# A change to a kernel

A Trainium2 kernel in Tile for eight cores. Each change is traced through the code before it is run; then its result is given, and at the end why.

## The inputs

From the reference program:

~~~python
kernel_name = 'mk_macaron_d2_jaxref_r8_6435d7'
~~~

The reference program's inputs, by name, type and shape, before any split over the cores:

~~~text
L0_attn_x: bfloat16 [8, 256, 128]
L0_attn_Wq: bfloat16 [4, 128, 128]
L0_attn_bq: bfloat16 [4, 128]
L0_attn_Wk: bfloat16 [4, 128, 128]
L0_attn_bk: bfloat16 [4, 128]
L0_attn_Wv: bfloat16 [4, 128, 128]
L0_attn_bv: bfloat16 [4, 128]
L0_attn_Wo: bfloat16 [4, 128, 128]
L0_attn_bo: bfloat16 [4, 128]
L0_attn_ln1_s: bfloat16 [4, 128]
L0_attn_ln1_b: bfloat16 [4, 128]
L0_attn_W1: bfloat16 [4, 128, 512]
L0_attn_b1: bfloat16 [4, 512]
L0_attn_W2: bfloat16 [4, 512, 128]
L0_attn_b2: bfloat16 [4, 128]
L0_attn_ln2_s: bfloat16 [4, 128]
L0_attn_ln2_b: bfloat16 [4, 128]
L0_ffn_router_w: bfloat16 [8, 128]
L0_ffn_experts_bias: bfloat16 [8]
L0_ffn_w1: bfloat16 [8, 128, 256]
L0_ffn_w3: bfloat16 [8, 128, 256]
L0_ffn_w2: bfloat16 [8, 256, 128]
L0_ffn_sw1: bfloat16 [1, 128, 256]
L0_ffn_sw3: bfloat16 [1, 128, 256]
L0_ffn_sw2: bfloat16 [1, 256, 128]
L1_attn_W_attn: bfloat16 [128, 384]
L1_attn_b_attn: bfloat16 [384]
L1_attn_W_proj: bfloat16 [128, 128]
L1_attn_b_proj: bfloat16 [128]
L1_ffn_gate_w: bfloat16 [8, 128]
L1_ffn_w1: bfloat16 [8, 128, 512]
L1_ffn_w2: bfloat16 [8, 512, 128]
~~~

## The kernel

This version passes the check below. Parts that the changes do not touch are left out, as marked.

~~~python
import ml_dtypes
import numpy as np
import concourse.bass as bass
import concourse.tile as tile
from concourse import mybir
from concourse.kernels.custom_comms.mesh import tile_mesh_allgather_device
F32 = mybir.dt.float32
F16 = mybir.dt.float16
BF = mybir.dt.bfloat16
ACT = mybir.ActivationFunctionType
OP = mybir.AluOpType
AX = mybir.AxisListType
ET = mybir.EngineType
def input_shard_spec():
    return {"L0_attn_x": (("core_a", "core_b", "hbm"), None, None)}
class K:
    def __init__(self, tc, ins, outs):
        self.tc, self.nc, self.ins, self.outs = tc, tc.nc, ins, outs
        self.n = 0
        self.nst = {1e-5: 0, 1e-6: 0}
        self.pre = {}
    def w(self, shape, dt, tag, bufs=None):
        self.n += 1
        return self.work.tile(shape, dt, tag=tag, name=f"{tag}_{self.n}", bufs=bufs)
    def p(self, shape, dt, tag):
        self.n += 1
        return self.psum.tile(shape, dt, tag="bank", name=f"{tag}_{self.n}")
    def c(self, shape, dt, name):
        return self.const.tile(shape, dt, name=name)
    def inl(self, arr, dt, name, eng=None):
        arr = np.ascontiguousarray(arr)
        t = self.c(list(arr.shape), dt, name)
        src = self.nc.inline_tensor(arr)
        (eng or self.nc.sync).dma_start(out=t[:], in_=src[:])
        return t
# ... lines 36 to 63 left out
        nc, ins = self.nc, self.ins
# ... lines 65 to 67 left out
        W1, W3, W2 = {}, {}, {}
        def ld(e0, n, names, engs):
            t1 = self.c([128, n, 256], BF, f"mw1_{e0}")
            t3 = self.c([128, n, 256], BF, f"mw3_{e0}")
            t2 = self.c([128, n, 2, 128], BF, f"mw2_{e0}")
            a, b, c = names
            s = 0 if e0 == 8 else e0
            engs[0].dma_start(out=t1[:], in_=ins[a][s:s + n].rearrange("e d h -> d e h"))
            engs[1].dma_start(out=t3[:], in_=ins[b][s:s + n].rearrange("e d h -> d e h"))
            engs[2].dma_start(out=t2[:], in_=ins[c][s:s + n].rearrange("e (c p) d -> p e c d", p=128))
            for i in range(n):
                W1[e0 + i], W3[e0 + i], W2[e0 + i] = t1[:, i], t3[:, i], t2[:, i]
# ... lines 80 to 90 left out
        nc, ins = self.nc, self.ins
# ... lines 92 to 146 left out
        self.sel = self.inl(ssrc.astype(bf), BF, "sel")
# ... lines 148 to 157 left out
    def stats(self, z, eps):
        nc = self.nc
        st = self.st[eps][:, self.nst[eps]]
        self.nst[eps] += 1
        nc.vector.bn_stats(out=st[:, 0:6], in_=z)
        mv = self.w([128, 2], F32, "mv", bufs=4)
        nc.vector.bn_aggr(out=mv[:], in_=st)
        rs = self.w([128, 1], F32, "rs", bufs=4)
        self.last_pow = nc.gpsimd.tensor_tensor(out=rs[:], in0=mv[:, 1:2], in1=self.nhalf[:], op=OP.pow)
        return mv, rs
    def ln(self, z, eps, dt, tag, bufs=4):
        mv, rs = self.stats(z, eps)
        xh = self.w([128, 128], dt, tag, bufs=bufs)
        self.nc.vector.tensor_scalar(out=xh[:], in0=z, scalar1=mv[:, 0:1], scalar2=rs[:], op0=OP.subtract, op1=OP.mult)
        return xh
    def lnT(self, x, eps, precise):
        nc = self.nc
        hi = self.w([128, 256], F16, "xhi")
        lo = self.w([128, 256], BF, "xlo") if precise else None
        sts = [self.pre.pop(c) if c in self.pre else self.bn(x[c], eps) for c in range(2)]
        mr = [self.agg(sts[c]) for c in range(2)]
        pts = []
        for c in range(2):
            xh = self.w([128, 128], F32 if precise else F16, "xhf" if precise else "xhh", bufs=4)
            nc.vector.tensor_scalar(out=xh[:], in0=x[c], scalar1=mr[c][0][:, 0:1], scalar2=mr[c][1][:], op0=OP.subtract, op1=OP.mult)
            pt = self.p([128, 128], F32 if precise else F16, "sm")
            nc.tensor.transpose(out=pt[:], in_=xh[:], identity=(self.idf if precise else self.idh)[:])
            pts.append(pt)
        for c in range(2):
            s = slice(c * 128, (c + 1) * 128)
            if precise:
                nc.scalar.copy(out=hi[:, s], in_=pts[c][:])
            elif c == 1:
                nc.vector.tensor_copy(out=hi[:, s], in_=pts[c][:])
            else:
                nc.scalar.copy(out=hi[:, s], in_=pts[c][:])
        if precise:
            for c in range(2):
                s = slice(c * 128, (c + 1) * 128)
                nc.vector.tensor_tensor(out=lo[:, s], in0=pts[c][:], in1=hi[:, s], op=OP.subtract)
        return [hi, lo] if precise else [hi]
    def mmg(self, out, pairs):
        for i, (l, r) in enumerate(pairs):
            self.nc.tensor.matmul(out, lhsT=l, rhs=r, start=(i == 0), stop=(i == len(pairs) - 1))
    def rowsT(self, src, n, tag, f32=False):
        nc = self.nc
        pt = self.p([128, n], BF, "sm")
        nc.tensor.transpose(out=pt[:], in_=src[:], identity=self.idb[0:n, 0:n])
        t = self.c([128, n], BF, tag)
        nc.vector.tensor_copy(out=t[:], in_=pt[:])
        if not f32:
            return t
        t2 = self.c([128, n], F32, tag + "f")
        nc.vector.tensor_copy(out=t2[:], in_=pt[:])
        return t, t2
    def router(self, xs):
        nc = self.nc
        pl = self.p([128, 2, 8], F32, "sm")
        for c in range(2):
            s = slice(c * 128, (c + 1) * 128)
            self.mmg(pl[:, c], [(self.ones[:, 0:128], self.ebias[:])] + [(t[:, s], self.rwT[:]) for t in xs])
        lg = self.w([128, 2, 8], F32, "lg")
        nc.vector.tensor_copy(out=lg[:], in_=pl[:])
# ... lines 221 to 223 left out
        df = self.w([128, 2, 1], F32, "df")
        nc.vector.tensor_tensor(out=df[:], in0=m8[:, :, 0:1], in1=m8[:, :, 1:2], op=OP.subtract)
        th = self.w([128, 2, 1], F32, "th")
        nc.scalar.activation(out=th[:], in_=df[:], func=ACT.Tanh, scale=0.5)
        cw = self.w([128, 9, 2], F32, "cw")
        nc.gpsimd.memset(cw[:, 8], 0.5)
        return lg, m8, th, cw
    def router2(self, r, v=None):
# ... lines 232 to 238 left out
        for c in range(2):
            c1 = self.w([128, 8], F32, "c1")
            v.tensor_scalar(out=c1[:], in0=lg[:, c], scalar1=m8[:, c, 0:1], scalar2=wa[:, c], op0=OP.is_ge, op1=OP.mult)
            c2 = self.w([128, 8], F32, "c2")
            v.tensor_scalar(out=c2[:], in0=lg[:, c], scalar1=m8[:, c, 1:2], scalar2=wb[:, c], op0=OP.is_ge, op1=OP.mult)
            v.tensor_tensor(out=cw[:, 0:8, c], in0=c1[:], in1=c2[:], op=OP.add)
        return cw
    def moe_precise(self, x):
        nc = self.nc
        xs = self.lnT(x, 1e-5, True)
        self.rwT = self.rowsT(self.rw, 8, "rwT")
        self.load_late()
        W1, W3, W2 = self.mw
        acc = list(x)
        seq = [8] + list(range(8))
        cw, hs_ = None, {}
        with self.tc.manual_schedule(engines={ET.PE, ET.DVE}):
            for n in range(11):
                if n < 9:
                    e = seq[n]
                    pg = self.p([128, 2, 256], F32, "big")
                    pu = self.p([128, 2, 256], F32, "big")
                    for pp, W in ((pg, W1), (pu, W3)):
                        for hc in range(2):
                            hs = slice(hc * 128, (hc + 1) * 128)
                            self.mmg(pp[:, hc], [(W[e][:, hs], t[:]) for t in xs])
                    sg = self.w([128, 2, 256], F32, "sg", bufs=3)
                    h32 = self.w([128, 2, 256], F32, "h32", bufs=4)
# ... lines 267 to 271 left out
                    for hv in ([slice(0, 2)] if n < 8 else [slice(0, 1), slice(1, 2)]):
                        self.last_act = nc.scalar.copy(out=hh[:, hv], in_=h32[:, hv])
                    if 1 <= n <= 7:
                        nc.gpsimd.tensor_tensor(out=hl[:], in0=h32[:], in1=hh[:], op=OP.subtract)
                    hs_[n] = (hh, hl)
                if n == 0:
                    rt, h0 = self.router(xs), (hl, h32, hh)
                if n == 1:
                    nc.vector.tensor_tensor(out=h0[0][:], in0=h0[1][:], in1=h0[2][:], op=OP.subtract)
                    cw = self.router2(rt)
                if n >= 2:
                    m = n - 2
                    e = seq[m]
                    po = self.p([128, 2, 128], F32, "sm")
                    for c in range(2):
                        s = slice(c * 128, (c + 1) * 128)
                        self.mmg(po[:, c], [(t[:, hc, s], W2[e][:, hc]) for t in hs_[m] for hc in range(2)])
                    for c in range(2):
                        na = self.w([128, 128], F32, f"acc{c}", bufs=3)
# ... lines 291 to 293 left out
                if n == 8:
                    for hv in (0, 1):
                        nc.vector.tensor_tensor(out=hl[:, hv], in0=h32[:, hv], in1=hh[:, hv], op=OP.subtract)
        return acc
    def moe_fast(self, x):
        nc = self.nc
        W1, W3, W2 = self.mw
        pacc = None
        seq = [8, 7, 0, 1, 2, 3, 4, 5, 6]
        cw, hs_, po, pd = None, {}, None, {}
        with self.tc.manual_schedule(engines={ET.PE}):
            pg0 = self.p([128, 2, 256], F32, "big")
            self.warm_after(pg0[:], 16)
            xs = self.lnT(x, 1e-5, False)
            for n in range(13):
                if n < 9:
                    e = seq[n]
                    pg = pg0 if n == 0 else self.p([128, 2, 256], F32, "big")
                    pu = self.p([128, 2, 256], F32, "big")
                    for pp, W in ((pg, W1), (pu, W3)):
                        for hc in range(2):
                            hs = slice(hc * 128, (hc + 1) * 128)
                            self.mmg(pp[:, hc], [(W[e][:, hs], xs[0][:])])
                    if n == 0:
                        cw = self.router2(self.router(xs), nc.gpsimd)
                        pacc = self.p([128, 2, 128], F32, "sm")
                    sg = self.w([128, 2, 256], F16, "sgh", bufs=3)
                    self.last_act = nc.scalar.activation(out=sg[:], in_=pg[:], func=ACT.Silu)
                    hh = self.w([128, 2, 256], F16, "hh16", bufs=4)
                    nc.vector.tensor_tensor(out=hh[:], in0=sg[:], in1=pu[:], op=OP.mult)
                    hs_[n] = hh
                m = n - 2
                if 0 <= m < 9:
                    e = seq[m]
                    if m % 2 == 0:
                        po = self.p([128, 2, 2, 128], F32, "big")
                    for c in range(2):
                        s = slice(c * 128, (c + 1) * 128)
                        self.mmg(po[:, m % 2, c], [(hs_[m][:, hc, s], W2[e][:, hc]) for hc in range(2)])
                    if m % 2 == 1 or m == 8:
                        k = m // 2
                        pd[k] = self.w([128, 2, 2, 128], F16, "prod")
                        for q in range(2 if m < 8 else 1):
                            e = seq[2 * k + q]
                            if k in (1, 3):
                                for c in range(2):
# ... lines 340 to 348 left out
    def addx(self, x, pacc):
        out = []
        for c in range(2):
            t = self.w([128, 128], F32, f"acc{c}", bufs=3)
            self.nc.vector.tensor_tensor(out=t[:], in0=pacc[:, c], in1=x[c], op=OP.add)
            self.pre[c] = self.bn(t[:], 1e-5)
            out.append(t[:])
        return out
    def preload(self, func):
        with self.tc.issue_after(self.last_act.ins):
            self.nc.scalar.preload_act_table(func)
    def mm(self, o, l, r_, st=False, sp=False):
        return self.nc.tensor.matmul(o, lhsT=l, rhs=r_, start=st, stop=sp, skip_group_check=True)
    def warm_after(self, t, n):
        with self.tc.issue_after(self.last_pe.ins):
            self.warm(t, n)
    def warm(self, t, n, cols=512):
        for _ in range(n):
            self.mm(t, self.ones[:, 0:128], self.brow[:, 0, 0:cols], st=True, sp=True)
    def br(self, i, nm, j=None):
        o, n = self.boff[nm]
        if j is not None:
            o, n = o + j * 128, 128
        return self.brow[:, i, o:o + n]
    def bn(self, z, eps):
        nc = self.nc
        st = self.st[eps][:, self.nst[eps]]
        self.nst[eps] += 1
        nc.vector.bn_stats(out=st[:, 0:6], in_=z)
        return st
    def agg(self, st):
        nc = self.nc
        mv = self.w([128, 2], F32, "mv", bufs=4)
        nc.vector.bn_aggr(out=mv[:], in_=st)
        rs = self.w([128, 1], F32, "rs", bufs=4)
        self.last_pow = nc.gpsimd.tensor_tensor(out=rs[:], in0=mv[:, 1:2], in1=self.nhalf[:], op=OP.pow)
        return mv, rs
    def xhat(self, z, mr, tag="xhf"):
        xh = self.w([128, 128], F32, tag, bufs=4)
        self.nc.vector.tensor_scalar(out=xh[:], in0=z, scalar1=mr[0][:, 0:1], scalar2=mr[1][:], op0=OP.subtract, op1=OP.mult)
        return xh
    def xhat16(self, z, mr):
        xh = self.w([128, 128], F16, "xhh", bufs=4)
        self.nc.vector.tensor_scalar(out=xh[:], in0=z, scalar1=mr[0][:, 0:1], scalar2=mr[1][:], op0=OP.subtract, op1=OP.mult)
        return xh
    def tr16(self, xh):
        pt = self.p([128, 128], F16, "sm")
        self.nc.tensor.transpose(out=pt[:], in_=xh[:], identity=self.idh[:])
        return pt
    def affine3(self, z, mr, which, i, tag):
        nc = self.nc
        y0 = self.w([128, 128], F32, "y0", bufs=2)
        nc.gpsimd.tensor_scalar(out=y0[:], in0=z[:], scalar1=mr[0][:, 0:1], scalar2=mr[1][:], op0=OP.subtract, op1=OP.mult)
        return self.affine(y0, which, i, tag)
    def tr(self, xh, n=0):
        pt = self.p([128, 512], F32, "sm")
        self.warm(pt[:], n)
        self.nc.tensor.transpose(out=pt[:, 0:128], in_=xh[:], identity=self.idf[:])
        return pt[:, 0:128]
    def split_hi(self, pt, i):
        hi = self.w([128, 128], F16, "xhi1", bufs=4)
        if i is None:
            self.nc.scalar.copy(out=hi[:], in_=pt[:])
        else:
            self.nc.scalar.mul(out=hi[:], in_=pt[:], mul=self.lncf[:, 8 + i:9 + i])
        return hi
    def split_lo(self, pt, hi, i):
        lo = self.w([128, 128], BF, "xlo1", bufs=4)
        if i is None:
            self.nc.vector.tensor_tensor(out=lo[:], in0=pt[:], in1=hi[:], op=OP.subtract)
        else:
            self.nc.vector.scalar_tensor_tensor(out=lo[:], in0=pt[:], scalar=self.lncf[:, 8 + i:9 + i], in1=hi[:], op0=OP.mult, op1=OP.subtract)
        return lo
    def affine(self, xh, which, i, tag):
        nc = self.nc
        y1 = self.w([128, 128], F32, "y1", bufs=2)
        nc.gpsimd.tensor_tensor(out=y1[:], in0=xh[:], in1=self.lnb[which + "_s"][:, i], op=OP.mult)
        y2 = self.w([128, 128], F32, tag, bufs=4)
        nc.gpsimd.tensor_tensor(out=y2[:], in0=y1[:], in1=self.lnb[which + "_b"][:, i], op=OP.add)
        return y2[:]
    def qkv_bias(self, i):
        A = []
        for c in range(2):
            tk = self.p([128, 128], F32, "big")
            tq = self.p([128, 2, 128], F32, "big")
            t = (tk[:], tq[:, 0], tq[:, 1])
            for n, nm in enumerate(("k", "q", "v")):
                self.mm(t[n], self.br(i, "b" + nm), self.ones[:, 0:128], st=(n < 2))
                if i:
                    self.mm(t[n], self.aw["W" + nm][:, i], self.lncb[:, 11 + i:12 + i].broadcast_to([128, 128]))
            A.append(t)
        return A
    def qkv(self, A, i, xp, last):
        for n, nm in enumerate(("k", "q", "v")):
            self.mm(A[n], self.aw["W" + nm][:, i], xp[:], sp=last)
    def attn(self, x0):
        with self.tc.manual_schedule(engines={ET.PE, ET.Activation, ET.DVE, ET.Pool}):
# ... lines 446 to 448 left out
            mr = [self.agg(st[0])]
            st.append(self.bn(x0[1], 1e-5))
            mr.append(self.agg(st[1]))
            self.lncb, self.lncf = self.rowsT(self.lnrow, 16, "lnc", f32=True)
            A = self.qkv_bias(0)
            xh = [self.xhat(x0[0], mr[0], "xres")]
            pt = [self.tr(xh[0])]
            xh.append(self.xhat(x0[1], mr[1], "xres"))
            pt.append(self.tr(xh[1]))
            hi = [self.split_hi(pt[c], None) for c in range(2)]
            self.qkv(A[0], 0, hi[0], False)
# ... lines 460 to 466 left out
    def attn_block(self, i, x, nxt, x0):
        nc = self.nc
        C = range(2)
        S = [slice(c * 128, (c + 1) * 128) for c in C]
# ... lines 471 to 477 left out
        def ex(c, s):
            self.last_act = nc.scalar.activation(out=ekq[c][:, s], in_=A[c][s], func=ACT.Exp, bias=self.neg1[:])
        def kst(c):
            nc.vector.scalar_tensor_tensor(out=kk[c][:], in0=ekq[c][:, 0], scalar=1.0, in1=A[c][0], op0=OP.min, op1=OP.max, accum_out=ks[:, c:c + 1])
        def kvst(c):
            t = self.w([128, 128], F32, "kvt")
            nc.vector.scalar_tensor_tensor(out=t[:], in0=kk[c][:], scalar=1.0, in1=A[c][2], op0=OP.mult, op1=OP.mult, accum_out=kv[:, c:c + 1])
        e1 = [self.w([128, 128], F32, f"e1{c}") for c in C]
        def e1t(c, v):
            v.tensor_scalar(out=e1[c][:], in0=ekq[c][:, 1], scalar1=1.0, scalar2=-1.0, op0=OP.min, op1=OP.add)
        def qst(c):
            nc.vector.scalar_tensor_tensor(out=qq[c][:], in0=e1[c][:], scalar=1.0, in1=A[c][1], op0=OP.add, op1=OP.max)
# ... lines 490 to 501 left out
        self.preload(ACT.Gelu_apprx_tanh)
        e1t(0, nc.gpsimd)
        kst(0)
        kvst(0)
# ... lines 506 to 509 left out
        kg = self.w([128, 1], F32, "kg")
        nc.gpsimd.tensor_scalar(out=kg[:], in0=ks[:, 0:1], scalar1=ks[:, 1:2], scalar2=1e-30, op0=OP.add, op1=OP.max)
        rk2 = self.w([128, 1], F32, "rk2")
        nc.gpsimd.tensor_tensor(out=rk2[:], in0=kg[:], in1=self.neg1[:], op=OP.pow)
        qst(0)
        kvst(1)
        den = [self.w([128, 128], F32, f"den{c}") for c in C]
        npsi = [self.w([128, 128], F16, f"npsi{c}") for c in C]
        nc.vector.tensor_scalar(out=den[0][:], in0=qq[0][:], scalar1=nks6[:], scalar2=-1.0, op0=OP.mult, op1=OP.add)
        qst(1)
        kvs = self.w([128, 1], F32, "kvs")
        nc.gpsimd.tensor_tensor(out=kvs[:], in0=kv[:, 0:1], in1=kv[:, 1:2], op=OP.add)
        cc = self.w([128, 1], F32, "cvec")
        nc.gpsimd.tensor_tensor(out=cc[:], in0=kvs[:], in1=rk2[:], op=OP.mult)
        chl = self.w([128, 2], BF, "chl")
        nc.gpsimd.tensor_copy(out=chl[:, 0:1], in_=cc[:])
        nc.gpsimd.tensor_tensor(out=chl[:, 1:2], in0=cc[:], in1=chl[:, 0:1], op=OP.subtract)
        with nc.allow_low_precision(reason="correction factor enters the matmul in f16"):
            nc.vector.reciprocal(out=npsi[0][:], in_=den[0][:])
        nc.scalar.activation(out=den[1][:], in_=qq[1][:], func=ACT.Identity, scale=nks6[:], bias=self.neg1[:])
        wo = self.aw["Wo"][:, i]
        wof = self.w([128, 128], F16, "wof")
        nc.scalar.mul(out=wof[:], in_=wo, mul=cc[:])
        with nc.allow_low_precision(reason="correction factor enters the matmul in f16"):
            nc.vector.reciprocal(out=npsi[1][:], in_=den[1][:])
        for c in C:
# ... lines 536 to 538 left out
        for c in C:
            for f in range(4):
                self.mm(ph[c][f // 2][:, f % 2], self.br(i, "b1", f), self.ones[:, 0:128], st=(f % 2 == 0))
        self.warm(pf[1][:], 3)
        for c in C:
            self.mm(pf[c][:, 0:128], self.ones[:, 0:128], self.br(i, "b2"), st=True)
        def gg(c):
            a1 = self.w([128, 128], F32, "a1")
            nc.scalar.activation(out=a1[:], in_=pa[c][:], func=ACT.Gelu_apprx_tanh)
            a2 = self.w([128, 128], F32, "a2")
            nc.scalar.activation(out=a2[:], in_=a1[:], func=ACT.Gelu_apprx_tanh)
            return a2
        def zz(a, r):
            z = self.w([128, 128], F32, "z", bufs=4)
            nc.vector.tensor_tensor(out=z[:], in0=a[:], in1=r, op=OP.add)
            return z
# ... lines 555 to 558 left out
        z1 = zz(a1_, x[1])
        m0 = self.agg(s0)
        s1 = self.bn(z1[:], 1e-6)
        m1 = self.agg(s1)
        xh0 = self.xhat16(z0[:], m0)
        p0 = self.tr16(xh0)
        nhi = [self.w([128, 128], F16, f"nhi{c}") for c in C]
        xh1 = self.xhat16(z1[:], m1)
        p1 = self.tr16(xh1)
        nc.vector.tensor_scalar(out=nhi[0][:], in0=p0[:], scalar1=self.lncf[:, i:i + 1], scalar2=self.lncf[:, 4 + i:5 + i], op0=OP.mult, op1=OP.add)
        nc.vector.tensor_scalar(out=nhi[1][:], in0=p1[:], scalar1=self.lncf[:, i:i + 1], scalar2=self.lncf[:, 4 + i:5 + i], op0=OP.mult, op1=OP.add)
        t1 = self.w([128, 128], F32, "y1d")
        nc.vector.scalar_tensor_tensor(out=t1[:], in0=z1[:], scalar=m1[0][:, 0:1], in1=self.lnb["ln1_s"][:, i], op0=OP.subtract, op1=OP.mult)
        x11 = self.w([128, 128], F32, "y2", bufs=4)
        nc.vector.scalar_tensor_tensor(out=x11[:], in0=t1[:], scalar=m1[1][:], in1=self.lnb["ln1_b"][:, i], op0=OP.mult, op1=OP.add)
        x1 = [self.affine3(z0, m0, "ln1", i, "y2"), x11[:]]
        if i == 3:
            xb = []
            for c in C:
                t = self.w([128, 128], F32, "xb")
                nc.gpsimd.tensor_tensor(out=t[:], in0=x0[c], in1=self.lnb["ln2_b"][:, i], op=OP.add)
                xb.append(t)
        hh = []
        for c in C:
            for f in range(4):
                self.mm(ph[c][f // 2][:, f % 2], self.aw["W1"][:, i, f * 128:(f + 1) * 128], nhi[c][:], sp=True)
        for c in C:
            h = self.w([128, 4, 128], F16, "hB")
            for f in (0, 2):
                nc.scalar.activation(out=h[:, f:f + 2], in_=ph[c][f // 2][:], func=ACT.Gelu_apprx_tanh)
            hh.append(h)
        fo = []
        for c in C:
            for f in range(4):
                self.last_pe = self.mm(pf[c][:, 0:128], hh[c][:, f], self.aw["W2"][:, i, f], sp=(f == 3))
            t = self.w([128, 128], F32, "fo")
            self.last_act = nc.scalar.activation(out=t[:], in_=pf[c][:, 0:128], func=ACT.Gelu_apprx_tanh)
            fo.append(t)
        self.preload(ACT.Exp if i < 3 else ACT.Silu)
        z0 = zz(fo[0], x1[0])
        b0 = self.bn(z0[:], 1e-6)
        if i == 3:
            m0 = self.agg(b0)
            def last(c, z, m, t0):
                t = self.w([128, 128], F32, f"acc{c}", bufs=3)
                nc.vector.scalar_tensor_tensor(out=t[:], in0=t0[:], scalar=m[1][:], in1=xb[c][:], op0=OP.mult, op1=OP.add)
                self.pre[c] = self.bn(t[:], 1e-5)
                return t[:]
            z1 = zz(fo[1], x1[1])
            m1 = self.agg(self.bn(z1[:], 1e-6))
            ts = []
            for z, m in ((z0, m0), (z1, m1)):
                t0 = self.w([128, 128], F32, "xhf", bufs=4)
                nc.vector.scalar_tensor_tensor(out=t0[:], in0=z[:], scalar=m[0][:, 0:1], in1=self.lnb["ln2_s"][:, i], op0=OP.subtract, op1=OP.mult)
                ts.append(t0)
            return [last(0, z0, m0, ts[0]), last(1, z1, m1, ts[1])], None
        z1 = zz(fo[1], x1[1])
        m0 = self.agg(b0)
        A2 = self.qkv_bias(i + 1)
        s1 = self.bn(z1[:], 1e-6)
        m1 = self.agg(s1)
        xh0 = self.xhat(z0[:], m0)
        p0 = self.tr(xh0, 2)
        xh1 = self.xhat(z1[:], m1)
        p1 = self.tr(xh1)
        hi0 = self.split_hi(p0, i)
        hi1 = self.split_hi(p1, i)
        self.qkv(A2[0], i + 1, hi0, False)
        lo0 = self.split_lo(p0, hi0, i)
        self.qkv(A2[0], i + 1, lo0, True)
        xo = [self.affine(xh0, "ln2", i, "xres"), self.affine(xh1, "ln2", i, "xres")]
        return xo, (p1, hi1, A2)
    def ff_begin(self, pre):
        nc = self.nc
        if pre:
            self.preload(ACT.Exp)
        self.sm = self.w([128, 2, 1], F32, "smx")
        self.ph0 = self.p([128, 2, 256], F32, "big")
        self.xT = self.w([128, 256], F16, "xhi")
        self.ex = self.w([128, 2, 8], F32, "ex")
        self.mr, self.xh = {}, {}
    def ff_agg(self, c):
        self.mr[c] = self.agg(self.pre.pop(c))
    def ff_xh(self, c, xc):
        self.xh[c] = self.xhat16(xc, self.mr[c])
    def ff_T(self, c):
        nc = self.nc
        s = slice(c * 128, (c + 1) * 128)
        pt = self.tr16(self.xh[c])
        if c == 0:
            nc.scalar.copy(out=self.xT[:, s], in_=pt[:])
        else:
            nc.vector.tensor_copy(out=self.xT[:, s], in_=pt[:])
    def ff_r(self, c):
        nc = self.nc
        pl = self.p([128, 8], F32, "sm")
        self.mmg(pl[:], [(self.xT[:, c * 128:(c + 1) * 128], self.gwT[:])])
        nm = self.w([128, 1], F32, "nm")
        nc.vector.tensor_reduce(out=nm[:], in_=pl[:], axis=AX.X, op=OP.max, negate=True)
        self.last_act = nc.scalar.activation(out=self.ex[:, c], in_=pl[:], func=ACT.Exp, bias=nm[:], accum_out=self.sm[:, c])
    def ffn1(self, x, final=False):
        if not hasattr(self, "gwT"):
            self.gwT = self.rowsT(self.gw, 8, "gwT")
        with self.tc.manual_schedule(engines={ET.PE, ET.Activation, ET.DVE}):
            return self.ffn1_body(x, final)
    def ffn1_body(self, x, final):
        nc = self.nc
        xs = []
        if not final:
            self.ff_begin(True)
            self.warm_after(self.ph0[:], 8)
            for c in range(2):
                self.ff_agg(c)
            for c in range(2):
                self.ff_xh(c, x[c])
            for c in range(2):
                self.ff_T(c)
            for c in range(2):
                self.ff_r(c)
            self.preload(ACT.Gelu)
        else:
            for c in range(2):
                xh = self.w([128, 128], F16, "fxh")
                nc.gpsimd.tensor_copy(out=xh[:], in_=x[c])
                xl = self.w([128, 128], BF, "fxl")
                nc.gpsimd.tensor_tensor(out=xl[:], in0=x[c], in1=xh[:], op=OP.subtract)
                xs.append((xh, xl))
        xT, ph0, ex = self.xT, self.ph0, self.ex
        sm = self.sm
        rc = self.w([128, 2, 1], F32, "rc")
        pr = self.w([128, 2, 8], F32, "pp")
        npr = self.w([128, 2, 8], F32, "npr")
        p3 = self.w([128, 2, 24], BF, "p3")
        r1 = self.w([128, 2, 8], F32, "r1")
        rcb = rc[:].broadcast_to([128, 2, 8])
        def probs():
            nc.vector.tensor_scalar(out=sm[:], in0=sm[:], scalar1=2.0, scalar2=None, op0=OP.mult)
            nc.vector.reciprocal(out=rc[:], in_=sm[:])
            nc.vector.tensor_tensor(out=p3[:, :, 0:8], in0=ex[:], in1=rcb, op=OP.mult)
            nc.vector.tensor_tensor(out=pr[:], in0=ex[:], in1=rcb, op=OP.mult)
            nc.vector.tensor_tensor(out=p3[:, :, 8:16], in0=pr[:], in1=p3[:, :, 0:8], op=OP.subtract)
            nc.vector.tensor_tensor(out=r1[:], in0=pr[:], in1=p3[:, :, 0:8], op=OP.subtract)
            nc.vector.tensor_tensor(out=p3[:, :, 16:24], in0=r1[:], in1=p3[:, :, 8:16], op=OP.subtract)
            nc.gpsimd.tensor_scalar(out=npr[:], in0=pr[:], scalar1=-1.0, scalar2=None, op0=OP.mult)
        pT = self.pTc
        rank = self.w([128, 8, 2], F32, "rank")
        g = self.w([128, 8, 2], F32, "g")
        hh, po, st = {}, {}, {"pacc": None}
        def W(e):
            hh[e] = self.w([128, 4, 256], F16, "hF", bufs=4)
            for q in range(2):
                ph = ph0 if (e == 0 and q == 0) else self.p([128, 2, 256], F32, "big")
                for f in range(2):
                    ff = q * 2 + f
                    self.mmg(ph[:, f], [(self.fw1[e][:, ff * 128:(ff + 1) * 128], xT[:])])
                self.last_act = nc.scalar.activation(out=hh[e][:, 2 * q:2 * q + 2], in_=ph[:], func=ACT.Gelu)
        def out(e):
            n, k = e // 2, e % 2
            if e >= 6:
                n, k = e - 3, 0
            if n not in po:
                po[n] = self.p([128, 2 if n < 3 else 1, 2, 128], F32, "big")
            for c in range(2):
                s = slice(c * 128, (c + 1) * 128)
                self.mmg(po[n][:, k, c], [(hh[e][:, f, s], self.fw2[e][:, f]) for f in range(4)])
        def trp():
            ptp = self.p([24, 2, 128], BF, "sm")
            for c in range(2):
                nc.tensor.transpose(out=ptp[:, c], in_=p3[:, c], identity=self.idb[:])
            nc.vector.tensor_copy(out=pT[0:24], in_=ptp[:])
        SG = {(3, 1), (5, 1), (7, 1)}
        def pb(n):
            pbt = self.p([128, 2, 256], F32, "sm")
            for k in range(2):
                self.mmg(pbt[:, k], [(self.esel[:, 2 * n + k], pT[:])])
            pbs[n] = pbt
        def cmp(n):
            for k in range(2):
                for c in range(2):
                    e = 2 * n + k
                    if (e, c) in SG:
                        continue
                    junk = self.w([128, 256], BF, "junk")
                    nc.vector.tensor_scalar(out=junk[:], in0=pbs[n][:, k], scalar1=pr[:, c, e:e + 1], scalar2=0.0, op0=OP.is_gt, op1=OP.add,
                                            accum_out=rank[:, e, c:c + 1])
        def sgn(n):
            for k in range(2):
                for c in range(2):
                    e = 2 * n + k
                    if (e, c) in SG:
                        junk = self.w([128, 256], BF, "junka")
                        sr = self.w([128, 1], F32, "sr")
                        nc.scalar.activation(out=junk[:], in_=pbs[n][:, k], func=ACT.Sign, bias=npr[:, c, e:e + 1], accum_out=sr[:])
                        self.last_rank = nc.gpsimd.tensor_scalar(out=rank[:, e, c:c + 1], in0=sr[:], scalar1=0.5, scalar2=127.75, op0=OP.mult, op1=OP.add)
        def gat(n):
            nc.vector.scalar_tensor_tensor(out=g[:, 2 * n:2 * n + 2], in0=rank[:, 2 * n:2 * n + 2], scalar=64.0,
                                           in1=pr[:, :, 2 * n:2 * n + 2].rearrange("p c e -> p e c"), op0=OP.is_lt, op1=OP.mult)
        pbs, pd = {}, {}
        def prod(n):
            if n < 3:
                pd[n] = self.w([128, 2, 2, 128], F16, "prodf", bufs=4)
                nc.vector.tensor_tensor(out=pd[n][:], in0=po[n][:], in1=g[:, 2 * n:2 * n + 2, :, None].broadcast_to([128, 2, 2, 128]), op=OP.mult)
            else:
                pd[n] = self.w([128, 1, 2, 128], F16, "prodg", bufs=2)
                nc.vector.tensor_tensor(out=pd[n][:, 0], in0=po[n][:, 0], in1=g[:, n + 3, :, None].broadcast_to([128, 2, 128]), op=OP.mult)
        def base():
            st["pacc"] = self.p([128, 2, 128], F32, "sm")
            for s_ in range(2):
                for c, (xh, xl) in enumerate(xs):
                    self.mm(st["pacc"][:, s_], self.perm[:, c, s_], xh[:], st=(s_ == 0 and c == 0))
                    self.mm(st["pacc"][:, s_], self.perm[:, c, s_], xl[:])
        def summ(n):
            pacc = st["pacc"]
            for k in range(2 if n < 3 else 1):
                if not xs:
                    self.last_pe = nc.tensor.matmul(pacc[:], lhsT=self.idh[:], rhs=pd[n][:, k], start=(n == 0 and k == 0), stop=(n == 4))
                    continue
                for c in range(2):
                    for s_ in range(2):
                        self.last_pe = self.mm(pacc[:, s_], self.perm[:, c, s_], pd[n][:, k, c], sp=(n == 4))
        def mask():
            if not final:
                with self.tc.issue_after(self.last_rank.ins):
                    self.attn1_mask()
        seq = "W0 W1 P t0 b0 b1 c0 W2 o0 c1 s1 g0 W3 o1 p0 b2 W4 o2 c2 s2 g1 b3 W5 o3 p1 c3 s3 W6 o4 g2 W7 o5 p2 B0 S0 S1 m0 o6 g3 p3 S2 o7 p4 S3 S4"
        fns = dict(W=W, o=out, P=probs, t=trp, b=pb, c=cmp, s=sgn, g=gat, p=prod, S=summ, B=base, m=mask)
        for t in seq.split():
            fns[t[0]]() if t[0] in "PtBm" else fns[t[0]](int(t[1]))
        pacc = st["pacc"]
        return pacc if final else self.addx(x, pacc)
    def attn1_consts(self):
        nc = self.nc
        self.wqm = self.c([128, 4, 128], BF, "wqm")
        self.bqm = self.c([128, 4, 128], BF, "bqm")
        self.pTc = self.c([128, 2, 128], BF, "pT")
        nc.gpsimd.memset(self.pTc[:], 0.0)
        self.mneg = []
        for k in range(3):
            t = self.c([128, 128], F32, f"mneg{k}")
            nc.gpsimd.memset(t[:], 0.0)
            self.mneg.append(t)
        self.va = []
        for c in range(2):
            t = self.c([128, 16, 9], F16, f"va{c}")
            nc.gpsimd.memset(t[:, :, 8:9], 1.0)
            self.va.append(t)
    def attn1_mask(self):
        nc = self.nc
        nc.gpsimd.tensor_tensor(out=self.wqm[:], in0=self.wattn[:, None, 0:128].broadcast_to([128, 4, 128]), in1=self.cm[:], op=OP.mult)
        nc.gpsimd.tensor_tensor(out=self.bqm[:], in0=self.brow2[:, None, 0:128].broadcast_to([128, 4, 128]), in1=self.cm[:], op=OP.mult)
    def attn1(self, x):
        with self.tc.manual_schedule(engines={ET.PE, ET.Activation, ET.DVE}):
            return self.attn1_body(x)
    def attn1_body(self, x):
        nc = self.nc
        mm, mneg, va = self.mm, self.mneg, self.va
        self.preload(ACT.Exp)
        R = [slice(32 * g, 32 * g + 32) for g in range(4)]
        mqb = self.mq2[:, None, 128:256].broadcast_to([128, 4, 128])
        mkb = self.mk2[:, None, 128:256].broadcast_to([128, 4, 128])
        mq2b = self.mq2[:, None, 128:256].broadcast_to([128, 2, 128])
        mk2b = self.mk2[:, None, 128:256].broadcast_to([128, 2, 128])
        pq = [self.p([128, 4, 128], F32, "big") for c in range(2)]
        with self.tc.issue_after(self.last_pe.ins):
            for c in range(2):
                for j in range(4):
                    mm(pq[c][:, j], self.bqm[:, j], self.ones[:, 0:128], st=(j == 0))
            pS = [self.p([128, 4, 128], F32, "big") for g in range(4)]
            for g in range(4):
                mm(pS[g][:], self.idb[:], mqb, st=True)
        xT = self.lnT(x, 1e-5, False)[0]
        S = [slice(0, 128), slice(128, 256)]
        kT = self.w([128, 256], F16, "kT", bufs=1)
        qm = [self.w([128, 4, 128], F16, f"qm{c}", bufs=1) for c in range(2)]
        def kq_proj(c, kcopy):
            pk = self.p([128, 128], F32, "sm")
            mm(pk[:], self.brow2[:, 128:256], self.ones[:, 0:128], st=True)
            mm(pk[:], self.wattn[:, 128:256], xT[:, S[c]], sp=True)
            for j in range(4):
                mm(pq[c][:, j], self.wqm[:, j], xT[:, S[c]], sp=True)
            kcopy(out=kT[:, S[c]], in_=pk[:])
            nc.scalar.mul(out=qm[c][:], in_=pq[c][:], mul=8.0 ** -0.5)
        kq_proj(0, nc.vector.tensor_copy)
        for j in range(4):
            for g in range(4):
                mm(pS[g][:, j], qm[0][R[g], j], kT[R[g], 0:128], sp=True)
        kq_proj(1, nc.scalar.copy)
        for c in range(2):
            pv = self.p([128, 128], F32, "sm")
            mm(pv[:], self.ones[:, 0:128], self.brow2[:, 256:384], st=True)
            mm(pv[:], xT[:, S[c]], self.wattn[:, 256:384], sp=True)
            nc.scalar.copy(out=va[c][:, :, 0:8], in_=pv[:].rearrange("p (h d) -> p h d", d=8))
        P0 = self.w([128, 16, 128], F16, "P0", bufs=1)
        P1 = self.w([128, 16, 2, 128], F16, "P1", bufs=1)
        S1, ST = {}, {}
        def s1(j2, gs):
            for g in gs:
                S1[j2, g] = self.p([128, 2, 256], F32, "big")
                mm(S1[j2, g][:, :, 128:256], self.idb[:], mq2b, st=True)
            for jj in range(2):
                for g in gs:
                    mm(S1[j2, g][:, jj], qm[1][R[g], 2 * j2 + jj], kT[R[g], :], sp=True)
        def mx0(g):
            nc.vector.tensor_reduce(out=mneg[0][:, 32 * g:32 * g + 4], in_=pS[g][:], axis=AX.X, op=OP.max, negate=True)
        def mx1(j2, g):
            o = 32 * g + 2 * j2
            nc.vector.tensor_reduce(out=mneg[1 + j2][:, o:o + 2], in_=S1[j2, g][:], axis=AX.X, op=OP.max, negate=True)
        def mxT(k, cp):
            pt = self.p([128, 128], F32, "sm")
            nc.tensor.transpose(out=pt[:], in_=mneg[k][:], identity=self.idf[:])
            t = self.w([128, 128], F16, f"mT{k}", bufs=1)
            cp(out=t[:], in_=pt[:])
            return t
        def fill(k, gs):
            for g in gs:
                t = ST[k, g] = self.p([128, 4, 128] if k == 0 else [128, 2, 2, 128], F32, "big")
                mm(t[:] if k == 0 else t[:, :, 1], self.idb[:], mkb if k == 0 else mk2b, st=True)
        def kq(k, gs):
            for r in range(4):
                for g in gs:
                    if k == 0:
                        mm(ST[k, g][:, r], kT[R[g], 0:128], qm[0][R[g], r])
                    else:
                        jj, kh = r // 2, r % 2
                        mm(ST[k, g][:, jj, kh], kT[R[g], kh * 128:kh * 128 + 128], qm[1][R[g], 2 * (k - 1) + jj])
        def sel(k, gs, mT):
            for r in range(4):
                for g in gs:
                    if k == 0:
                        mm(ST[k, g][:, r], self.sel[R[g], r], mT[R[g], :], sp=True)
                    else:
                        jj, kh = r // 2, r % 2
                        mm(ST[k, g][:, jj, kh], self.sel[R[g], 2 * (k - 1) + jj], mT[R[g], :], sp=True)
        def exps(k, gs):
            for g in gs:
                o = P0[:, 4 * g:4 * g + 4] if k == 0 else P1[:, 4 * g + 2 * (k - 1):4 * g + 2 * k]
                self.last_act = nc.scalar.activation(out=o, in_=ST[k, g][:], func=ACT.Exp)
        py, out = [None, None], [None, None]
        def fin_a(c):
            rr = self.w([128, 16, 1], F32, "rr")
            nc.vector.reciprocal(out=rr[:], in_=py[c][:, :, 8:9])
            yy = self.w([128, 16, 8], F16, "yy")
            nc.vector.tensor_tensor(out=yy[:], in0=py[c][:, :, 0:8], in1=rr[:].broadcast_to([128, 16, 8]), op=OP.mult)
            return yy
        def fin_b(c, yy):
            pt = self.p([128, 128], F16, "big")
            nc.tensor.transpose(out=pt[:], in_=yy[:].rearrange("p h d -> p (h d)"), identity=self.idh[:])
            if c:
                self.ff_T(0)
            yT = self.w([128, 128], F16, "yT")
            nc.vector.tensor_copy(out=yT[:], in_=pt[:])
            po = self.p([128, 128], F32, "big")
            mm(po[:], self.ones[:, 0:128], self.brow2[:, 384:512], st=True)
            self.last_pe = mm(po[:], yT[:], self.wproj[:], sp=True)
            na = self.w([128, 128], F32, f"acc{c}", bufs=3)
            nc.vector.tensor_tensor(out=na[:], in0=po[:], in1=x[c], op=OP.add)
            self.pre[c] = self.bn(na[:], 1e-5)
            out[c] = na[:]
        ALL, A3 = range(4), range(3)
        s1(0, ALL)
        for g in ALL:
            mx0(g)
        fill(0, A3)
        m0 = mxT(0, nc.scalar.copy)
        kq(0, A3)
        for g in ALL:
            mx1(0, g)
        sel(0, A3, m0)
        exps(0, A3)
        s1(1, (0, 1))
        fill(0, [3])
        kq(0, [3])
        sel(0, [3], m0)
        m1 = mxT(1, nc.scalar.copy)
        exps(0, [3])
        s1(1, (2, 3))
        for g in ALL:
            mx1(1, g)
        fill(1, ALL)
        kq(1, ALL)
        sel(1, ALL, m1)
        exps(1, ALL)
        fill(2, ALL)
        kq(2, ALL)
        m2 = mxT(2, nc.vector.tensor_copy)
        sel(2, ALL, m2)
        exps(2, ALL)
        py[0] = self.p([128, 16, 9], F32, "sm")
        for h in range(16):
            mm(py[0][:, h], P0[:, h], va[0][:, h], st=True, sp=True)
        self.ff_begin(False)
        fin_b(0, fin_a(0))
        self.ff_agg(0)
        self.warm(self.ph0[:], 1)
        py[1] = self.p([128, 16, 9], F32, "sm")
        for j2 in range(2):
            for g in range(4):
                for h in (4 * g + 2 * j2, 4 * g + 2 * j2 + 1):
                    for kh in range(2):
                        mm(py[1][:, h], P1[:, h, kh], va[kh][:, h], st=(kh == 0), sp=(kh == 1))
                if j2:
                    self.warm(self.ph0[:, 0], 1, 256)
        yy = fin_a(1)
        self.ff_xh(0, out[0])
        fin_b(1, yy)
        self.ff_r(0)
        self.ff_agg(1)
        self.warm(self.ph0[:], 3)
        self.ff_xh(1, out[1])
        self.ff_T(1)
        self.ff_r(1)
        self.preload(ACT.Gelu)
        return out
    def gather(self, x):
        nc, tc = self.nc, self.tc
        mine = self.c([128, 2, 128], BF, "mine")
        every = self.c([128, 8, 256], BF, "every")
        nc.vector.tensor_copy(out=mine[:], in_=x[:])
        with tc.collective(replica_groups=[list(range(8))], shared_outs=[every[:]], sems=1) as cc:
            (recv,) = cc.sems
            cc.remote_dma_broadcast_einops(every[:], mine[:].rearrange("p c f -> p (c f)"), remote_sem=recv, repeat="R p f -> S p R f")
            cc.wait_inc(recv, 16, acquire=[every[:]])
        nc.sync.dma_start(out=self.outs[0].rearrange("b (p s) d -> p b (s d)", s=2), in_=every[:])
    def run(self):
        tc, nc = self.tc, self.nc
        with tc.tile_pool(name="const", bufs=1) as self.const, tc.tile_pool(name="work", bufs=2) as self.work, \
                tc.tile_pool(name="ps", bufs=8, space=bass.MemoryType.PSUM) as self.psum:
# ... lines 986 to 995 left out
def kernel(tc, ins, outs):
    K(tc, ins, outs).run()
~~~

## The check

Each version is built for the chip and then run in the instruction-level simulator with its race detector on. The run must end, and the outputs must be finite and agree with the reference within bounds. A version can fail by a data race, a semaphore race, a deadlock, NaN or inf, wrong values, a read of memory that it has not written, or a refusal by the build. The simulator fills memory that was never written with NaN and refuses most reads of bytes that still belong to an earlier tile. Tile gives a tile its slot at its first write; tiles of one tag take their slots in the order in which the code first writes them, while other ready work may be reordered; a deadlock over slots is found when the kernel is built.

## Change 1, to the kernel above

~~~diff
--- before.py
+++ after.py
@@ -677,12 +677,13 @@
                 self.ff_r(c)
             self.preload(ACT.Gelu)
         else:
-            for c in range(2):
-                xh = self.w([128, 128], F16, "fxh")
-                nc.gpsimd.tensor_copy(out=xh[:], in_=x[c])
-                xl = self.w([128, 128], BF, "fxl")
-                nc.gpsimd.tensor_tensor(out=xl[:], in0=x[c], in1=xh[:], op=OP.subtract)
-                xs.append((xh, xl))
+            with self.tc.issue_after(self.last_pow.ins):
+                for c in range(2):
+                    xh = self.w([128, 128], F16, "fxh")
+                    nc.gpsimd.tensor_copy(out=xh[:], in_=x[c])
+                    xl = self.w([128, 128], BF, "fxl")
+                    nc.gpsimd.tensor_tensor(out=xl[:], in0=x[c], in1=xh[:], op=OP.subtract)
+                    xs.append((xh, xl))
         xT, ph0, ex = self.xT, self.ph0, self.ex
         sm = self.sm
         rc = self.w([128, 2, 1], F32, "rc")
@@ -726,7 +727,7 @@
             for c in range(2):
                 nc.tensor.transpose(out=ptp[:, c], in_=p3[:, c], identity=self.idb[:])
             nc.vector.tensor_copy(out=pT[0:24], in_=ptp[:])
-        SG = {(3, 1), (5, 1), (7, 1)}
+        SG = {(4, 0), (4, 1), (5, 0), (5, 1)}
         def pb(n):
             pbt = self.p([128, 2, 256], F32, "sm")
             for k in range(2):
@@ -780,7 +781,7 @@
             if not final:
                 with self.tc.issue_after(self.last_rank.ins):
                     self.attn1_mask()
-        seq = "W0 W1 P t0 b0 b1 c0 W2 o0 c1 s1 g0 W3 o1 p0 b2 W4 o2 c2 s2 g1 b3 W5 o3 p1 c3 s3 W6 o4 g2 W7 o5 p2 B0 S0 S1 m0 o6 g3 p3 S2 o7 p4 S3 S4"
+        seq = "W0 W1 P t0 b0 b2 c0 W2 o0 W3 b1 c1 g0 s2 o1 p0 W4 b3 o2 c3 W5 o3 g1 p1 B0 S0 W6 o4 S1 g2 g3 W7 o5 p2 m0 o6 p3 S2 o7 p4 S3 S4"
         fns = dict(W=W, o=out, P=probs, t=trp, b=pb, c=cmp, s=sgn, g=gat, p=prod, S=summ, B=base, m=mask)
         for t in seq.split():
             fns[t[0]]() if t[0] in "PtBm" else fns[t[0]](int(t[1]))
@@ -873,16 +874,16 @@
             for g in gs:
                 t = ST[k, g] = self.p([128, 4, 128] if k == 0 else [128, 2, 2, 128], F32, "big")
                 mm(t[:] if k == 0 else t[:, :, 1], self.idb[:], mkb if k == 0 else mk2b, st=True)
-        def kq(k, gs):
-            for r in range(4):
+        def kq(k, gs, rs=range(4)):
+            for r in rs:
                 for g in gs:
                     if k == 0:
                         mm(ST[k, g][:, r], kT[R[g], 0:128], qm[0][R[g], r])
                     else:
                         jj, kh = r // 2, r % 2
                         mm(ST[k, g][:, jj, kh], kT[R[g], kh * 128:kh * 128 + 128], qm[1][R[g], 2 * (k - 1) + jj])
-        def sel(k, gs, mT):
-            for r in range(4):
+        def sel(k, gs, mT, rs=range(4)):
+            for r in rs:
                 for g in gs:
                     if k == 0:
                         mm(ST[k, g][:, r], self.sel[R[g], r], mT[R[g], :], sp=True)
@@ -923,21 +924,26 @@
         kq(0, A3)
         for g in ALL:
             mx1(0, g)
-        sel(0, A3, m0)
+        fill(0, [3])
+        for r in range(4):
+            sel(0, A3, m0, (r,))
+            kq(0, [3], (r,))
+        sel(0, [3], m0)
         exps(0, A3)
         s1(1, (0, 1))
-        fill(0, [3])
-        kq(0, [3])
-        sel(0, [3], m0)
-        m1 = mxT(1, nc.scalar.copy)
-        exps(0, [3])
         s1(1, (2, 3))
         for g in ALL:
             mx1(1, g)
-        fill(1, ALL)
-        kq(1, ALL)
-        sel(1, ALL, m1)
-        exps(1, ALL)
+        m1 = mxT(1, nc.scalar.copy)
+        exps(0, [3])
+        fill(1, A3)
+        kq(1, A3)
+        sel(1, A3, m1)
+        exps(1, A3)
+        fill(1, [3])
+        kq(1, [3])
+        sel(1, [3], m1)
+        exps(1, [3])
         fill(2, ALL)
         kq(2, ALL)
         m2 = mxT(2, nc.vector.tensor_copy)
~~~

### Trace

1. The hunks in order.
 - Final branch of `ffn1_body`: the four Pool casts (tags "fxh", "fxl") are put under `issue_after(self.last_pow.ins)`.
 - `SG` changes from `(3,1),(5,1),(7,1)` to all four pairs with e = 4, 5.
 - `seq` is reordered: `c2`, `s1` and `s3` leave, `s2` stays, and `b2`, `B0`, `S0`, `S1`, `m0` and several others move. This touches PSUM tag "bank" (8 slots) and "hF" (4), "sr", "junk", "junka" and "prodf".
 - `kq` and `sel` gain `rs=range(4)`.
 - `attn1_body`: `fill(0,[3])` and its kq matmuls for r=0..2 move before the end of `sel(0,A3)`, both `s1(1,..)` calls come together, `m1` comes later, and fill/kq/sel/exps of k=1 split into A3 and [3].

2. Does `last_pow` exist, and can the edge close a cycle? `agg` sets `self.last_pow = nc.gpsimd.tensor_tensor(...)`, and `.ins` is taken from another Pool result in `issue_after(self.last_rank.ins)`. The printed order in `attn1_body` ends with `ff_agg(1)`, which calls `agg`. The final branch needs `x[c]`, which are `attn1`'s `out` tiles, as well as the state made by `ff_begin(False)`, so that pow is traced earlier. It needs `mv` from bn_aggr of `na`, and nothing of "fxh" or "fxl". The edge runs forwards on one engine, and the data waits on `x[c]` remain. Two "fxh" and two "fxl" tiles fit the pool's default of two buffers. Closed. The call in `run` is left out.

3. Is every rank element written before `gat` reads it? The element set is e=0..7, c=0..1. `c0` writes e 0,1; `c1` writes e 2,3; `c3` writes e 6,7, all through DVE `accum_out`, since none of these is in `SG` now. `s2` loops k=0,1 and c=0,1, so e=4,5 for both c, and writes rank through Pool. `cmp(2)` would skip all four, so dropping `c2` loses nothing. `sgn(1)` and `sgn(3)` would do nothing. Reads: `g0` needs e 0,1 after `c0`; `g1` follows `c1`; `g2` follows `s2`; `g3` follows `c3`. All 16 elements are covered.

4. Is the Sign rank equal to the count? `sr = gt - lt` over 256 tokens, and the token itself is a tie. With gt + lt = 255, `0.5*sr + 127.75` is gt + 0.25, below 64.0 exactly when gt ≤ 63. If the three-bf16 reconstruction in `pbs` makes the self difference nonzero, the value is gt + 0.75 or gt - 0.25, and the same cut holds. Other exact ties would shift it by halves: with t other ties the value is gt + t/2 + 0.25, which differs from strict counting only for equal fp32 probabilities at the border. The bias `npr` holds all 16 negated probabilities, so the new columns 4 and 5 of c=0 and 1 are written. The values hold for generic draws.

5. Operands of the new Sign instructions. ACT reads PSUM `pbs[2][:, k]`, a [128,256] slice of one bank, and writes SBUF "junka" and "sr"; Pool reads SBUF `sr` and writes SBUF `rank`, so Pool never touches PSUM. The table question: Sign sits among the 1-ULP functions in the Trainium skill, which says the cheap ones fill every set; its list there is not exhaustive, but a table load would cost time only. "sr" turns over twice in four uses: the third ACT write waits for Pool's first rank op, which depends on `sr` #1 and not on any later ACT work. No cycle.

6. Does the new sequence read anything early?
 - `b2` comes after `t0`, so `pT` rows 0:24 are there; rows 24:128 are zeroed by the memset in `attn1_consts`.
 - `p0` needs `o0 o1` and `g0`: the sequence has `o0 ... g0 s2 o1 p0`.
 - `p1` follows `o2`, `o3` and `g1`.
 - `p2` follows `o4`, `o5` and `g2`.
 - `p3` reads `g[:, 6]` and `po[3]` from `o6`; `p4` reads `g[:, 7]` and `po[4]` from `o7`. `g3` precedes both.
 - `B0` precedes `S0`, and S0 to S4 each follow their `prod`.
 - In the non-final call the first `summ(0)`, k=0 still carries `start`. In the final call `base` starts the bank before `S0`. `stop` at n=4 is last.
 - `m0` needs `last_rank`, set by `s2`.

7. Tag "hF", four slots. `W4` needs slot of hh[0], read by `o0`; `W5` needs `o1`; `W6` needs `o2`; `W7` needs `o3`. Each `o` stands before the corresponding W in `seq`. Under manual order PE has already issued these readers. Closed.

8. Can the PSUM slots lock up in the reordered FFN? PE, ACT and DVE keep program order.
 - First stretch: ph0 and three more "big" tiles, then ptp, pb0, pb2. Gelus 0 and 1 come first on ACT, the ptp copy precedes `c0` on DVE, so slots return without later PE work.
 - At `W3`/`b1`: po0 must wait for `o1`; pb2 waits for `s2`, behind the W3 Gelus. PE reaches b1 having issued W3, so ACT can run to `s2`. Only po0 depends on later PE work; at most one of eight is stuck.
 - At `W4`: p0 on DVE follows c1 and g0, whose inputs pb0 and pb1 are already issued.
 - At `b3`, `W5`, `o3`: po1 is held until p1.
 - At `W6`, `o4`, `W7`: pacc and po2 are held.
 - At `o6`, `o7`: pacc, po3 and po4; p2 waits for `g2`, whose rank needs ACT's `s2`, long before.
 The held count stays near three, and the rest drain. No lock.

9. Cross-engine wait of `B0` in the final call: PE waits for Pool's casts. Pool might have rank ops placed ahead of them; those wait for `s2`, whose matmul `b2` precedes `B0` on PE. No loop back.

10. Slots in attention. After the projections pS holds four banks, and `s1(0, ALL)` makes eight. `mx0` frees pS; `fill(0,A3)` takes three, `mxT(0)` one: eight again. `fill(0,[3])` needs a ninth tile: it waits for `m0`'s copy on ACT, or for `mx1(0,g)` on DVE, both fed by matmuls already issued. Then `s1(1,(0,1))`, `s1(1,(2,3))` take four beside the ST0 four. `m1`'s tile needs `exps(0,A3)` (earlier on ACT, fed by the sels) or `mx1(1)`. `exps(0,[3])` follows the copy on ACT, but `sel(0,[3])` is already issued. `fill(1,A3)` and `fill(1,[3])` take slots freed by `mx1(1)` and the exps; `fill(2,ALL)` follows `exps(1,[3])`. No cycle.

11. Does the interleaving break accumulation or collide row tiles? For r=0: sel writes `ST[0,0..2][:,0]`, then kq writes `ST[0,3][:,0]`; r=3 likewise at column block 3; `sel(0,[3],m0)` follows over r=0..3. `fill(0,[3])` comes first with `st=True` and clears that bank's bits only. Two row tiles could collide within a bank, a hazard which the Trainium skill names for TensorE writes; here row tile g writes only bank ST[0,g], and g=3 has its own tile. Each block still gets fill, kq, sel once. The fill itself is a full-height matmul, in PE program order before the row-tile ones, as in the other fills; the order of its completion is given by the skill, matmuls finishing in program order.

12. Could `m1` read a half-written buffer after the move? `mxT(1)` transposes `mneg[1]`, written by `mx1(0,..)`; `mx1(1,..)` writes `mneg[2]`, a different tile. `exps(1,A3)` and `exps(1,[3])` write disjoint parts of P1: g=3 gives rows 12:14, others 0:2, 4:6, 8:10. All 16 P0 heads are written by the two `exps(0,..)` calls before `py[0]`.

13. Weighing. No step leaves a fault. The riskiest new access is `gat(2)`'s read of `rank[:, 4:6]`, now wholly produced by the ACT and Pool path; `s2` ahead of `g2`, with `rank[:, e, c:c + 1]` for all four pairs, closes it. What remains is an unprinted caller or a numeric tie. The forecast is a pass.

Verdict before the run: it passes the check (chance of passing: 91 in 100).

### Result

The version passed the check.

## Why change 1 passed

A near version read memory that it had not written, or went out of bounds:

~~~text
concourse.bass_interp.WorkerFailure: Worker process crashed during simulation: 1 (exit code 1), 2 (exit code 1), 3 (exit code 1), 4 (exit code 1), 5 (exit code 1), 6 (exit code 1), 7 (exit code 1), 8 (exit code 1)
Worker 1 raised RuntimeError: Attempt to read data for psum tensor big_555_1904 (id: 145) accessed memory that's potentially conflicting with
- big_535_1846 (line 27, id: 139)
~~~

From that version to this one:

~~~diff
--- before.py
+++ after.py
@@ -782,5 +782,5 @@
                 with self.tc.issue_after(self.last_rank.ins):
                     self.attn1_mask()
-        seq = "W0 W1 P t0 b0 b2 c0 W2 o0 W3 b1 c1 g0 s2 o1 p0 W4 b3 o2 g1 p1 c3 W5 o3 B0 S0 W6 o4 S1 g2 g3 W7 o5 p2 m0 o6 p3 S2 o7 p4 S3 S4"
+        seq = "W0 W1 P t0 b0 b2 c0 W2 o0 W3 b1 c1 g0 s2 o1 p0 W4 b3 o2 c3 W5 o3 g1 p1 B0 S0 W6 o4 S1 g2 g3 W7 o5 p2 m0 o6 p3 S2 o7 p4 S3 S4"
         fns = dict(W=W, o=out, P=probs, t=trp, b=pb, c=cmp, s=sgn, g=gat, p=prod, S=summ, B=base, m=mask)
         for t in seq.split():
~~~

The easiest place to break the new `seq` is where `prod(1)` reads `po[1]`. For n < 3, `out` allocates `po[n]` as [128, 2, 2, 128] and fills only `po[n][:, k, c]`: `out(2)` writes k = 0 and `out(3)` writes k = 1. `prod(1)` takes all of it, `in0=po[n][:]`. It may therefore run only after `o2` and `o3`, as well as after `g1`. The new text `o2 c3 W5 o3 g1 p1` keeps that order, and the kernel before the change had it too: `W5 o3 p1`.

The near version wrote `o2 g1 p1 c3 W5 o3`, so half of `po[1]` had not been written when `prod(1)` was traced. Tile orders a read after the writes traced before it and cannot add one traced later. The message says a read of `big_555_1904` met memory potentially conflicting with `big_535_1846`. It names neither the instruction nor `po[1]`, but its tile numbers fit: counting the `self.w` and `self.p` calls of the near `seq` back from the `po[1]` of `o2`, the twentieth before it (555 - 535) is the first `ph` of `W3`, an earlier "big" tile under the same tag "bank". Moving `g1 p1` behind `o3` is the whole difference between the two versions.

The deciding rule comes from the code (which half each `out` writes) and from the check, which refuses bytes of an earlier tile.

On a chip. No chip run of this version is shown, and a pass in the simulator leaves that open.

The trace in hindsight. The forecast was right. Step 6 decided it: "`p1` follows `o2`, `o3` and `g1`" is the ordering that the near version lacked. Step 13 nevertheless ranked the `rank` read of `gat(2)` as the riskiest, when the whole-tile read of `po[1]` was the one that broke nearby.

Step 8 is false in "at most one of eight is stuck" for `W3`: while `W3` is being issued the number is two, `po[0]` waiting for `o1` and `pbs[2]` waiting for `s2` behind the Gelus of `W3`. For the same reason "so slots return without later PE work" is false of `pbs[2]` in the first stretch. The step also holds tiles too early: at `b3` there is no `po[1]` yet, since `o2` comes after it, and at `W6` no `po[2]`, which `o4` allocates. Six slots remain during `W3`, so the conclusion stands. Step 4 is false in "the same cut holds" for gt - 0.25: at gt = 64 that is 63.75, which is still below 64.0. The pass does not show whether any rank met that border. Step 2 is false in saying that `attn1_body` ends with `ff_agg(1)`: `ff_xh(1, out[1])`, `ff_T(1)` and `ff_r(1)` follow it, but none of them calls `agg`, so `last_pow` is the one that the step names. Step 2 rested on the left-out `run` for the source of the final call's `x`. The pass settles the slot-deadlock doubt over `seq`, since a deadlock over slots is found when the kernel is built.

To carry over. When a schedule string is reordered, check for each PSUM tile filled by several steps that every filling step stands before the step that reads the whole tile, as `o2` and `o3` must stand before `p1`.
